# Transformer forward pass with embedding, lattice and causal attention, and experts

A Trainium2 kernel in raw Bass, and a series of changes to it. Each change is traced through the code, then its result is given.

The kernel runs four stages in order, `embed`, `lattice`, `causal` and `experts`, and the residual `hres` stays in SBUF across them. `lattice` takes 64 pairs of batch and head through a software pipeline: each iteration has `STEPS` = 44 steps and serves up to three heads at once, each 44 steps further along than the next. The tensor engine writes scores and transposed weights into seven PSUM banks, which `score_bank`, `gauss_bank` and `sine_bank` share. Scalar, vector and gpsimd work on them through SBUF rings such as `work`, `sinb`, `mag` and `wgt`. Semaphores that count finished tiles order the engines' writes, reads and reuse of the banks and slots.

## The inputs

The reference program's inputs, by name, type and shape:

~~~text
x: int32 [8, 1024]
L0_tok_turns: float32 [50257, 4]
L0_tok_poly_coeffs: float32 [4, 5, 64]
L0_attn_Wq: float32 [64, 512]
L0_attn_bq: float32 [512]
L0_attn_Wk: float32 [64, 512]
L0_attn_bk: float32 [512]
L0_attn_Wv: float32 [64, 512]
L0_attn_bv: float32 [512]
L0_attn_Wo: float32 [512, 64]
L0_attn_bo: float32 [64]
L0_ffn_ln1_w: float32 [64]
L0_ffn_ln2_w: float32 [64]
L0_ffn_wq: float32 [64, 64]
L0_ffn_wk: float32 [32, 64]
L0_ffn_wv: float32 [32, 64]
L0_ffn_wo: float32 [64, 64]
L0_ffn_router_w: float32 [8, 64]
L0_ffn_w1: float32 [8, 170, 64]
L0_ffn_w2: float32 [8, 64, 170]
L0_ffn_w3: float32 [8, 170, 64]
~~~

## The kernel

This version passes the check below. Parts that the changes do not touch are left out, as marked.

~~~python
import math
from contextlib import ExitStack
import concourse.bass as bass
from concourse import mybir
ALU = mybir.AluOpType
ACT = mybir.ActivationFunctionType
AX = mybir.AxisListType.X
F32 = mybir.dt.float32
BF16 = mybir.dt.bfloat16
I32 = mybir.dt.int32
P = 128
B, S, D = 8, 1024, 64
NT = B * S // P
TB = S // P
VOCAB, TURNS, DEGS = 50257, 4, 5
H = 8
NHEADS = B * H
PHI = (1.0 + math.sqrt(5.0)) / 2.0
C1 = PHI * math.sqrt(2.0) * 51.85
C2 = math.pi / PHI
ROUND = 1.5 * 2.0 ** 23
QSCALE = 1618.0 / (8.0 * 3.0)
EXPSCALE = 3.0 / (1618.0 * PHI * PHI)
TURN = C1 / (2.0 * math.pi)
EPS = 1e-5
def wait(eng, s, v):
    if not isinstance(v, int) or v > 0:
        eng.wait_ge(s, v)
def held(eng, s, v):
    if not isinstance(v, int) or v > 0:
        eng.wait_ge(s, v)
        eng.nop(nofuse=True)
def embed(nc, ident, hres, xT_dram, wvo, ids, turns, coeffs, Wv, bv, Wo, bo):
    with ExitStack() as ctx:
        def sb(name, shape, dt=F32):
            return ctx.enter_context(nc.sbuf_tensor(name, shape, dt))
        def sem(name):
            return ctx.enter_context(nc.semaphore(name))
# ... lines 39 to 63 left out
        ps_a = ctx.enter_context(nc.psum_tensor("ps_a", [P, 2, 512], F32))
        ps_e = ctx.enter_context(nc.psum_tensor("ps_e", [P, 2, 512], F32))
        ps_x = ctx.enter_context(nc.psum_tensor("ps_x", [P, 2, 1024], F32))
# ... lines 67 to 77 left out
        def _(sp):
            sp.dma_start(ids_i[:], ids.rearrange("b (t p) -> (b t) p", p=P)).then_inc(ids_in, 16)
            sp.dma_start(wv1[0:D, :], Wv).then_inc(w_in, 16)
            sp.dma_start(wv1[D:D + 1, :], bv.rearrange("(a n) -> a n", a=1)).then_inc(w_in, 16)
            sp.dma_start(wo_h[:], Wo.rearrange("(h d) o -> d h o", d=D)).then_inc(w_in, 16)
            sp.dma_start(bo_all[:], bo.partition_broadcast(P)).then_inc(w_in, 16)
            sp.wait_ge(zeroed, 2)
            for j in range(4):
                sp.dma_start(coef4[32 * j:32 * j + TURNS * DEGS, j * D:(j + 1) * D],
                             coeffs.rearrange("t d o -> (t d) o")).then_inc(coef_in, 16)
            for b in range(B):
                sp.wait_ge(nT_sb, b + 1)
                sp.dma_start(xT_dram[:, b * S:(b + 1) * S], xT[:, b % 2, :]).then_inc(nT_out[b % 2], 16)
            for n in nT_out:
                sp.wait_ge(n, 16 * B // 2)
        @block.gpsimd
        def _(pool):
            nc.gpsimd.memset(coef4[:], 0.0).then_inc(zeroed, 1)
            nc.gpsimd.memset(pw[:], 0.0).then_inc(zeroed, 1)
            pool.wait_ge(idx_ok, 1)
            for t in range(NT):
                nc.gpsimd.indirect_dma_start(
                    out=base[:, t, :], out_offset=None, in_=turns[:, :],
                    in_offset=bass.IndirectOffsetOnAxis(ap=idx[:, t:t + 1], axis=0)).then_inc(got, 16)
        @block.scalar
        def _(act):
            act.wait_ge(got, 16 * NT)
            nc.scalar.activation(mag[:], base[:], ACT.Abs).then_inc(magn, 1)
            nc.scalar.activation(sgn[:], base[:], ACT.Sign).then_inc(magn, 1)
            for g in range(NT // 4):
                act.wait_ge(pT, g + 1)
                if g >= 2:
                    act.wait_ge(emb, g - 1)
                nc.scalar.activation(pwT[:, g % 2, :], ps_a[:, g % 2, 0:P], ACT.Copy).then_inc(pT_sb, 1)
            act.wait_ge(wT, 1)
            nc.scalar.activation(wvT[:, 0:4, :], ps_x[0:D, 0, 0:4 * (D + 1)].rearrange("p (h c) -> p h c", h=4),
                                 ACT.Copy).then_inc(wT_sb, 1)
            nc.scalar.activation(wvT[:, 4:8, :], ps_x[0:D, 1, 0:4 * (D + 1)].rearrange("p (h c) -> p h c", h=4),
                                 ACT.Copy).then_inc(wT_sb, 1)
            act.wait_ge(wm, 1)
            nc.scalar.activation(wvo[:], ps_a[0:D + 1, 0, :], ACT.Copy).then_inc(wm_sb, 1)
            act.wait_ge(ln, 3)
            nc.scalar.activation(sq[:], cen[:], ACT.Square).then_inc(sqd, 1)
            act.wait_ge(ln, 5)
            nc.scalar.activation(std[:], var[:], ACT.Sqrt).then_inc(rooted, 1)
            for b in range(B):
                act.wait_ge(nT, b + 1)
                if b >= 2:
                    act.wait_ge(nT_out[b % 2], 16 * (b // 2))
                nc.scalar.activation(xT[:, b % 2, :], ps_x[0:D, b % 2, :], ACT.Copy).then_inc(nT_sb, 1)
        @block.vector
        def _(dve):
# ... lines 130 to 133 left out
            dve.wait_ge(magn, 2)
            nc.vector.tensor_scalar(rnd[:], mag[:], ROUND, -ROUND, ALU.add, ALU.add).then_inc(trunc, 1)
            dve.wait_ge(trunc, 1)
            nc.vector.tensor_tensor(over[:], rnd[:], mag[:], ALU.is_gt).then_inc(trunc, 1)
# ... lines 138 to 152 left out
            dve.wait_ge(emb_sb, NT // 8)
            nc.vector.tensor_reduce(s1[:], hres[:], AX, ALU.add).then_inc(ln, 1)
            dve.wait_ge(ln, 1)
            nc.vector.tensor_scalar(mean[:], s1[:], 1.0 / D, None, ALU.mult).then_inc(ln, 1)
            dve.wait_ge(ln, 2)
            nc.vector.tensor_tensor(cen[:], hres[:], mean[:].unsqueeze(2).to_broadcast([P, NT, D]),
# ... lines 159 to 162 left out
            dve.wait_ge(sqd, 1)
            nc.vector.tensor_reduce(s2[:], sq[:], AX, ALU.add).then_inc(ln, 1)
            dve.wait_ge(ln, 4)
            nc.vector.tensor_scalar(var[:], s2[:], 1.0 / D, EPS, ALU.mult, ALU.add).then_inc(ln, 1)
            dve.wait_ge(rooted, 1)
            nc.vector.reciprocal(rstd[:], std[:]).then_inc(ln, 1)
# ... lines 169 to 210 left out
def lattice(nc, ident, hres, xT_dram, wvo, Wq, bq, Wk, bk):
    RING = 8
    with ExitStack() as ctx:
        def sb(name, shape, dt=F32):
            return ctx.enter_context(nc.sbuf_tensor(name, shape, dt))
        def sem(name):
            return ctx.enter_context(nc.semaphore(name))
# ... lines 218 to 226 left out
        nturn = sb("nturn", [P, TB, S], BF16)
        ag = sb("ag", [P, 2 * TB, 512])
        work = sb("work", [P, RING, 512])
        sinb = sb("sinb", [P, RING, 512])
        mx = sb("mx", [P, 2, 2 * TB])
        nb = sb("nb", [P, 2, TB])
        ssum = sb("ssum", [P, TB])
        rs = sb("rs", [P, TB])
        negI = sb("negI", [P, P], BF16)
        halfpi = sb("halfpi", [P, 1])
        banks = ctx.enter_context(nc.psum_tensor("banks", [P, 7, 512], F32))
        outp = ctx.enter_context(nc.psum_tensor("outp", [P, 512], F32))
        names = ("consts loadq loadv projd qk_sb vald v_sb qk mags rounded kept factor filtered bias expd "
                 "recip weights weights2 turned xpose squared gauss agd cosd acd nned sined tmul summed av outd").split()
        (consts, loadq, loadv, projd, qk_sb, vald, v_sb, qk, mags, rounded, kept, factor, filtered, bias,
         expd, recip, weights, weights2, turned, xpose, squared, gauss, agd, cosd, acd, nned, sined, tmul, summed,
         av, outd) = (sem("l_" + n) for n in names)
        NTILE = 2 * TB
        NX = 2 * NTILE
        STEPS = 44
        SCORE = [5, 7, 9, 11] + list(range(12, 24))
        ABS, RND, KEEP, FACT, FILT = (1, 1, 2, 2, 3)
        PROJ, VAL = 18, 25 + STEPS
        EXP = STEPS + 3
        GAUSS = STEPS + 12
        SINE = STEPS + 28
        AV = [SINE + 6 + 8 * k // 5 for k in range(NTILE)]
        OUT = AV[-1] + 1
        EV = 2
        PACE = 2
        TURNS = EXP + 3
        DVE_ROWS = (TB // 2 - 1, TB - 1)
        block = ctx.enter_context(nc.Block())
        def over_heads(eng, iteration):
            iteration(0, 0)
            iteration(1, 1)
            with eng.Fori(1, NHEADS // 2 - 1) as i:
                iteration(2 * i, 0)
                iteration(2 * i + 1, 1)
            for t in range(NHEADS - 2, NHEADS + 2):
                iteration(t, t % 2)
        def stages(t, par, s):
            for stage in (2, 1, 0):
                g = t - stage
                if not isinstance(g, int) or 0 <= g < NHEADS:
                    yield g, (par - stage) % 2, s + STEPS * stage
        def score_bank(n):
            return banks[:, n % 4]
        def gauss_bank(d):
            return banks[:, 4 + d % 3]
        def sine_bank(k):
            return banks[:, 3 + k % 4]
        @block.sync
        def _(sp):
            def tokens(t):
                return xT_dram[:, bass.ds((t // H) * S, S)]
            def load_q(t):
                wait(sp, projd, 2 * t)
                h = t % H
                sp.dma_start(xq[0:D, :], tokens(t)).then_inc(loadq, 16)
                sp.dma_start(wqk[0:D, 0:D], Wq[:, bass.ds(h * D, D)]).then_inc(loadq, 16)
                sp.dma_start(wqk[0:D, D:P], Wk[:, bass.ds(h * D, D)]).then_inc(loadq, 16)
                sp.dma_start(wqk[D:D + 1, 0:D], bq.rearrange("(a n) -> a n", a=1)[:, bass.ds(h * D, D)]).then_inc(loadq, 16)
                sp.dma_start(wqk[D:D + 1, D:P], bk.rearrange("(a n) -> a n", a=1)[:, bass.ds(h * D, D)]).then_inc(loadq, 16)
            def load_v(t):
                wait(sp, vald, t)
                sp.dma_start(xv[0:D, :], tokens(t)).then_inc(loadv, 16)
            load_q(0)
            load_q(1)
            load_v(0)
            with sp.Fori(2, NHEADS) as t:
                load_q(t)
                load_v(t - 1)
            load_v(NHEADS - 1)
        @block.gpsimd
        def _(pool):
            nc.gpsimd.memset(xq[D:D + 1, :], 1.0).then_inc(consts, 1)
            pool.wait_ge(consts, 1)
            nc.gpsimd.memset(xv[D:D + 1, :], 1.0).then_inc(consts, 1)
            pool.wait_ge(consts, 2)
            nc.gpsimd.memset(negI[:], 0.0).then_inc(consts, 1)
            pool.wait_ge(consts, 3)
            nc.gpsimd.affine_select(out=negI[:], in_=negI[:], compare_op=ALU.not_equal, fill=-1.0,
                                    base=0, pattern=[[-1, P]], channel_multiplier=1).then_inc(consts, 1)
            nc.gpsimd.memset(halfpi[:], math.pi / 2).then_inc(consts, 1)
            pool.wait_ge(consts, 5)
            nc.gpsimd.memset(qT[D:P], 0.0).then_inc(consts, 1)
            pool.wait_ge(consts, 6)
            nc.gpsimd.memset(kT[D:P], 0.0).then_inc(consts, 1)
            def iteration(t, par):
                for s in range(STEPS):
                    for g, p, a in stages(t, par, s):
                        k = a - SINE - 5
                        if 0 <= k < NTILE:
                            wait(pool, tmul, NTILE * g + k + 1)
                            nc.gpsimd.tensor_tensor(sinb[:, k % RING], sinb[:, k % RING], work[:, k % RING],
                                                    ALU.add).then_inc(summed, 1)
                        j = a - EXP - 1
                        if 0 <= j < TB and j not in DVE_ROWS:
                            held(pool, recip, TB * g + j + 1)
                            nc.gpsimd.tensor_scalar(att[:, p, j], att[:, p, j], rs[:, j:j + 1], TURN,
                                                    ALU.mult, ALU.mult).then_inc(weights, 1)
                        if a - FACT in SCORE:
                            n = SCORE.index(a - FACT)
                            held(pool, kept, NTILE * g + n + 1)
                            nc.gpsimd.tensor_scalar(wgt[:, n % 4], wgt[:, n % 4], 1.0, PHI,
                                                    ALU.mult, ALU.add).then_inc(factor, 1)
            over_heads(pool, iteration)
        @block.scalar
        def _(act):
            act.wait_ge(consts, 7)
            def projections(g, p, c):
                wait(act, projd, 2 * g + c + 1)
                if c == 0:
                    wait(act, qk, NTILE * (g - 1))
                cols = slice(c * 512, (c + 1) * 512)
                nc.scalar.activation(qT[0:D, p, cols], outp[0:D], ACT.Copy, scale=QSCALE).then_inc(qk_sb, 1)
                nc.scalar.activation(kT[0:D, p, cols], outp[D:P], ACT.Copy).then_inc(qk_sb, 1)
            projections(0, 0, 0)
            projections(0, 0, 1)
            def iteration(t, par):
                for s in range(STEPS):
                    for c in range(2):
                        if s == PROJ + EV + 2 * c and (not isinstance(t, int) or t + 1 < NHEADS):
                            projections(t + 1, 1 - par, c)
                    for g, p, a in stages(t, par, s):
                        if a == VAL + EV:
                            wait(act, vald, g + 1)
                            wait(act, av, NTILE * g)
                            nc.scalar.activation(vo[:], outp[:].rearrange("p (t d) -> p t d", d=D),
                                                 ACT.Copy, scale=1.0 / TURN).then_inc(v_sb, 1)
                        j = a - EXP
                        if 0 <= j < TB:
                            wait(act, bias, TB * g + j + 1)
                            nc.scalar.activation(att[:, p, j], att[:, p, j], ACT.Exp,
                                                 bias=nb[:, p, j:j + 1], scale=EXPSCALE,
                                                 accum_out=ssum[:, j:j + 1]).then_inc(expd, 1)
                        k = a - SINE - 1
                        if 0 <= k < NTILE:
                            wait(act, xpose, NX * g + NTILE + k + 1)
                            if k < RING:
                                wait(act, agd, NTILE * (g + 1) - RING + k + 1)
                            else:
                                wait(act, summed, NTILE * g + k - RING + 1)
                            nc.scalar.activation(work[:, k % RING], sine_bank(k), ACT.Sin,
                                                 bias=halfpi[:, 0:1], scale=-C2 / TURN).then_inc(cosd, 1)
                        k = a - SINE - 3
                        if 0 <= k < NTILE:
                            wait(act, nned, NTILE * g + k + 1)
                            nc.scalar.activation(sine_bank(k), sine_bank(k), ACT.Sin,
                                                 scale=2.0 * math.pi * (1.0 - 2.0 ** -22)).then_inc(sined, 1)
                    for g, p, a in stages(t, par, s):
                        d = a - GAUSS - 1
                        if 0 <= d < NTILE:
                            wait(act, xpose, NX * g + d + 1)
                            if d < RING:
                                wait(act, summed, NTILE * g - RING + d + 1)
                            else:
                                wait(act, agd, NTILE * g + d - RING + 1)
                            nc.scalar.activation(work[:, d % RING], gauss_bank(d), ACT.Square,
                                                 scale=1.0 / TURN).then_inc(squared, 1)
                    for g, p, a in stages(t, par, s):
                        if a - ABS in SCORE:
                            n = SCORE.index(a - ABS)
                            wait(act, qk, NTILE * g + n + 1)
                            wait(act, kept, NTILE * g + n - 3)
                            nc.scalar.activation(mag[:, n % 4], score_bank(n), ACT.Abs).then_inc(mags, 1)
                    for g, p, a in stages(t, par, s):
                        d = a - GAUSS - 1
                        if 0 <= d < NTILE:
                            wait(act, squared, NTILE * g + d + 1)
                            nc.scalar.activation(work[:, d % RING], work[:, d % RING], ACT.Exp,
                                                 scale=-1.0 / PHI).then_inc(gauss, 1)
            over_heads(act, iteration)
        @block.vector
        def _(dve):
            def iteration(t, par):
                for s in range(STEPS):
                    for g, p, a in stages(t, par, s):
                        k = a - SINE - 2
                        if 0 <= k < NTILE:
                            wait(dve, cosd, NTILE * g + k + 1)
                            nc.vector.tensor_tensor(work[:, k % RING], sine_bank(k), work[:, k % RING],
                                                    ALU.mult).then_inc(acd, 1)
                        k = a - SINE - 4
                        if 0 <= k < NTILE:
                            wait(dve, sined, NTILE * g + k + 1)
                            wait(dve, av, NTILE * g + k - RING + 1)
                            nc.vector.tensor_tensor(sinb[:, k % RING], sine_bank(k), ag[:, k],
                                                    ALU.mult).then_inc(tmul, 1)
                        if a == OUT:
                            wait(dve, av, NTILE * (g + 1))
                            hv = hres[:, bass.ds((g // H) * TB, TB), :]
                            nc.vector.tensor_tensor(hv, outp[:].rearrange("p (t d) -> p t d", d=D), hv,
                                                    ALU.add).then_inc(outd, 1)
                        j = a - EXP - 1
                        if 0 <= j < TB:
                            wait(dve, expd, TB * g + j + 1)
                            nc.vector.reciprocal(rs[:, j:j + 1], ssum[:, j:j + 1]).then_inc(recip, 1)
                        if a - RND in SCORE:
                            n = SCORE.index(a - RND)
                            wait(dve, mags, NTILE * g + n + 1)
                            wait(dve, filtered, NTILE * g + n - 3)
                            nc.vector.tensor_scalar(wgt[:, n % 4], mag[:, n % 4], 1.0 / 6.0, ROUND,
                                                    ALU.add, ALU.add).then_inc(rounded, 1)
                        if a - KEEP in SCORE:
                            n = SCORE.index(a - KEEP)
                            wait(dve, rounded, NTILE * g + n + 1)
                            nc.vector.scalar_tensor_tensor(wgt[:, n % 4], wgt[:, n % 4], ROUND, mag[:, n % 4],
                                                           ALU.subtract, ALU.is_gt).then_inc(kept, 1)
                    for g, p, a in stages(t, par, s):
                        d = a - GAUSS - 2
                        if 0 <= d < NTILE:
                            wait(dve, gauss, NTILE * g + d + 1)
                            nc.vector.tensor_tensor(ag[:, d], gauss_bank(d), work[:, d % RING],
                                                    ALU.mult).then_inc(agd, 1)
                        j = a - EXP - 1
                        if j in DVE_ROWS:
                            wait(dve, recip, TB * g + j + 1)
                            nc.vector.tensor_scalar(att[:, p, j], att[:, p, j], rs[:, j:j + 1], TURN,
                                                    ALU.mult, ALU.mult).then_inc(weights2, 1)
                        j = a - TURNS
                        if 0 <= j < TB:
# ... lines 450 to 454 left out
                            nc.vector.tensor_scalar(nturn[:, j], att[:, p, j], ROUND, -ROUND,
                                                    ALU.add, ALU.add).then_inc(turned, 1)
                    for g, p, a in stages(t, par, s):
                        if a - FILT in SCORE:
                            n = SCORE.index(a - FILT)
                            u, c = n // 2, n % 2
                            wait(dve, factor, NTILE * g + n + 1)
                            wait(dve, filtered, NTILE * g + n)
                            wait(dve, xpose, NX * (g - 1))
                            dve.nop(nofuse=True)
                            nc.vector.tensor_tensor_reduce(
                                att[:, p, u, c * 512:(c + 1) * 512], wgt[:, n % 4], score_bank(n), 1.0,
                                mx[:, p, n - 1:n] if c else -3.0e38, ALU.mult, ALU.max,
                                mx[:, p, n:n + 1]).then_inc(filtered, 1)
                        if a - FILT - 1 in SCORE and SCORE.index(a - FILT - 1) % 2 == 1:
                            n = SCORE.index(a - FILT - 1)
                            u = n // 2
                            wait(dve, filtered, NTILE * g + n + 1)
                            nc.vector.tensor_scalar(nb[:, p, u:u + 1], mx[:, p, n:n + 1], -EXPSCALE, None,
                                                    ALU.mult).then_inc(bias, 1)
            over_heads(dve, iteration)
        @block.tensor
        def _(pe):
            pe.wait_ge(consts, 7)
            def project(g, c):
                wait(pe, loadq, 80 * (g + 1))
                if c == 0:
                    wait(pe, outd, g - 2)
                else:
                    wait(pe, qk_sb, 4 * g + 2)
                nc.tensor.matmul(outp[:], wqk[:], xq[:, c * 512:(c + 1) * 512], start=True, stop=True).then_inc(projd, 1)
            project(0, 0)
            project(0, 1)
            def fill(g, p, bank, kt, half):
                wait(pe, weights, (TB - 2) * g + (TB // 2 - 1) * (half + 1))
                wait(pe, weights2, 2 * g + half + 1)
                for i in range(4):
                    mm = nc.tensor.matmul(bank[:, i * P:(i + 1) * P],
                                          att[:, p, 4 * half + i, kt * P:(kt + 1) * P], ident[:],
                                          is_transpose=True, start=(i == 0), stop=(i == 3), skip_group_check=True)
                mm.then_inc(xpose, 1)
            def iteration(t, par):
                for s in range(STEPS):
                    for g, p, a in stages(t, par, s):
                        k = a - SINE - 3
                        if 0 <= k < NTILE:
# ... lines 501 to 503 left out
                            for i in range(4):
                                mm = nc.tensor.matmul(sine_bank(k)[:, i * P:(i + 1) * P],
                                                      nturn[:, 4 * half + i, kt * P:(kt + 1) * P], negI[:],
                                                      start=False, stop=True, skip_group_check=True)
                            mm.then_inc(nned, 1)
                        if a in SCORE:
                            n = SCORE.index(a)
                            if n < 2:
                                wait(pe, qk_sb, 4 * (g + 1))
                            wait(pe, filtered, NTILE * g + n - 3)
                            if n == 3:
                                wait(pe, tmul, NTILE * (g - 2) + 13)
                            nc.tensor.matmul(score_bank(n), qT[:, p, (n // 2) * P:(n // 2 + 1) * P],
                                             kT[:, p, (n % 2) * 512:(n % 2 + 1) * 512],
                                             start=True, stop=True).then_inc(qk, 1)
                        j = a - EXP - PACE
                        if 0 <= j < TB:
                            wait(pe, expd, TB * g + j + 1)
                        d = a - GAUSS
                        if 0 <= d < NTILE:
                            if d < 3:
                                wait(pe, tmul, NTILE * (g - 1) + 14 + d)
                            else:
                                wait(pe, agd, NTILE * g + d - 2)
                            fill(g, p, gauss_bank(d), d // 2, d % 2)
                        k = a - SINE
                        if 0 <= k < NTILE:
                            if k == 0:
                                last = isinstance(g, int) and g == NHEADS - 1
                                wait(pe, filtered, NTILE * (g + 1 if last else g + 2))
                            elif k < 4:
                                wait(pe, agd, NTILE * g + (16, 14, 15)[k - 1])
                            else:
                                wait(pe, tmul, NTILE * g + k - 3)
                            fill(g, p, sine_bank(k), k // 2, k % 2)
                        if a in AV:
                            k = AV.index(a)
                            wait(pe, summed, NTILE * g + k + 1)
                            if k == 0:
                                wait(pe, v_sb, g + 1)
                            kt, half = k // 2, k % 2
                            for i in range(4):
                                o = (4 * half + i) * D
                                mm = nc.tensor.matmul(outp[:, o:o + D], sinb[:, k % RING, i * P:(i + 1) * P],
                                                      vo[:, kt, :], start=(k == 0 and i == 0),
                                                      stop=(k >= NTILE - 2), skip_group_check=True)
                            mm.then_inc(av, 1)
                        if a == VAL:
                            wait(pe, loadv, 16 * (g + 1))
# ... lines 553 to 563 left out
NH, NKV, HD = 4, 2, 16
NE, HID = 8, 170
NC = -(-NE * HID // P)
PAIRS = [(e, j) for e in range(NE) for j in range(HID * e // P, (HID * (e + 1) - 1) // P + 1)]
LAG = 2
EPS_RMS = 1e-6
def causal(nc, ident, hres, x2, wqk4, wvT, woT, ln1, cosT, sinT):
    with ExitStack() as ctx:
        def sb(name, shape, dt=F32):
            return ctx.enter_context(nc.sbuf_tensor(name, shape, dt))
        UNITS = [(qt, h) for qt in range(TB) for h in range(NH)]
        NU = len(UNITS)
# ... lines 576 to 602 left out
        sc = ctx.enter_context(nc.psum_tensor("c_sc", [P, 2, S], F32))
        pt = ctx.enter_context(nc.psum_tensor("c_pt", [P, 3, 512], F32))
        yp = ctx.enter_context(nc.psum_tensor("c_yp", [P, 512], F32))
        names = ("w_in consts wmul ln sqd rooted scaled xT xT_sb proj cosd sind roped pt_done pt_sb sc_done vd v_sb "
                 "maxed expd yd summed spread recip ynorm wo_add").split()
        (w_in, consts, wmul, ln, sqd, rooted, scaled, xT, xT_sb, proj, cosd, sind, roped, pt_done, pt_sb, sc_done,
         vd, v_sb, maxed, expd, yd, summed, spread, recip, ynorm, wo_add) = (ctx.enter_context(nc.semaphore("c_" + n)) for n in names)
        TURN_AT, APPLY_AT = 2, 3
        NORM_AT = APPLY_AT
        YT_AT, WO_AT = APPLY_AT + 2, APPLY_AT + 4
        PIECES = {9: "x", 13: "p0", 15: "p1", 17: "p2", 19: "p3", 21: "v"}
        SEQUENCE = [x for n in range(NU) for x in [n] + ([PIECES[n]] if n in PIECES else [])]
        SLOT = {kind: i % 2 for i, kind in enumerate(PIECES.values())}
        assert all(SEQUENCE.index(kind) % 2 == s for kind, s in SLOT.items()) and len(SEQUENCE) % 2 == 0
        def score_slot(n):
            return SEQUENCE.index(n) % 2
        def parts(n):
            return UNITS[n][0] // 4 + 1
# ... lines 621 to 631 left out
        RING = uses(False, False)
        FIRST, LAST = uses(True, False), uses(False, True)
        NR = len(RING)
        SHORT = NR - len(FIRST)
# ... lines 636 to 640 left out
        def bank(b, what):
            k = use(b, what) if isinstance(b, int) else RING.index(what) + 1 - SHORT
            return pt[:, k % 3]
        def turned(b, n, g=None):
            g = parts(n) - 1 if g is None else g
            over = n + TURN_AT >= NU
            return (b + 1, ("g", n - NU, g)) if over else (b, ("g", n, g))
        def at(b, n, lag):
            return (b, n - lag) if n >= lag else (b - 1, n - lag + NU)
        def steps(b):
            return APPLY_AT + 5 if isinstance(b, int) and b == B else NU
        def pieces(b):
            return not isinstance(b, int) or b + 1 < B
        def exists(b):
            return not isinstance(b, int) or 0 <= b < B
# ... lines 656 to 664 left out
        def _(sp):
            for dst, src in ((wqk[:], wqk4), (wv[:], wvT), (wo[:], woT), (cs[:], cosT), (sn[:], sinT),
                             (lnw[:], ln1.rearrange("(p a) -> p a", a=1))):
                sp.dma_start(dst, src).then_inc(w_in, 16)
            sp.wait_ge(w_in, 96)
        @block.gpsimd
        def _(pool):
            for tile, fill, n in ((mask, -1e30, 0), (one, 1.0, 2)):
                nc.gpsimd.memset(tile[:], 0.0).then_inc(consts, 1)
                pool.wait_ge(consts, n + 1)
                nc.gpsimd.affine_select(out=tile[:], in_=tile[:],
                                        compare_op=ALU.is_ge if tile is mask else ALU.not_equal, fill=fill,
                                        base=0, pattern=[[-1, P]], channel_multiplier=1).then_inc(consts, 1)
            nc.gpsimd.memset(own[:], 1.0).then_inc(consts, 1)
            for n, (base, sign) in enumerate(((0, 1), (31, -1))):
                pool.wait_ge(consts, 5 + n)
                nc.gpsimd.affine_select(out=own[:], in_=own[:], compare_op=ALU.is_ge, fill=0.0, base=base,
                                        pattern=[[-32 * sign, NH]], channel_multiplier=sign).then_inc(consts, 1)
            pool.wait_ge(consts, 7)
            def rope(b, par):
                held(pool, sind, 2 * b + 1)
                nc.gpsimd.tensor_tensor(q_r[:], q_r[:], q_s[:], ALU.add).then_inc(summed, 1)
                held(pool, summed, b + 1)
                for h in range(NH):
                    nc.gpsimd.tensor_scalar(q_h[:, par, h], q_r[:], own[:, h:h + 1], 1.0,
                                            ALU.mult, ALU.mult).then_inc(spread, 1)
                held(pool, sind, 2 * b + 2)
                nc.gpsimd.tensor_tensor(k_r[:, par], k_r[:, par], k_s[:], ALU.add).then_inc(roped, 1)
            rope(0, 0)
            def body(b, par):
                if exists(b - 1):
                    held(pool, pt_sb, use(b, ("w",)))
                    xv = x2[:, bass.ds((b - 1) * TB, TB), :]
                    hv = hres[:, bass.ds((b - 1) * TB, TB), :]
                    nc.gpsimd.tensor_tensor(hv, hv, xv, ALU.add).then_inc(wo_add, 1)
                if pieces(b):
                    rope(b + 1, 1 - par)
            over_batches(pool, body)
# ... lines 703 to 717 left out
            def values_out(b, par):
                wait(act, vd, b + 1)
                nc.scalar.activation(v[:, par], sc[:, SLOT["v"], 0:TB * NKV * HD], ACT.Copy).then_inc(v_sb, 1)
# ... lines 721 to 738 left out
        def _(dve):
            dve.wait_ge(w_in, 96)
            nc.vector.tensor_scalar(wqk[:, 0:2], wqk[:, 0:2], lnw[:, 0:1], 1.0 / math.sqrt(HD),
                                    ALU.mult, ALU.mult).then_inc(wmul, 1)
            nc.vector.tensor_scalar(wqk[:, 2:4], wqk[:, 2:4], lnw[:, 0:1], None, ALU.mult).then_inc(wmul, 1)
            nc.vector.tensor_scalar(wv[:], wv[:], lnw[:, 0:1], None, ALU.mult).then_inc(wmul, 1)
            nc.vector.tensor_reduce(s1[:], hres[:], AX, ALU.add).then_inc(ln, 1)
            dve.wait_ge(ln, 1)
            nc.vector.tensor_scalar(mean[:], s1[:], 1.0 / D, None, ALU.mult).then_inc(ln, 1)
            dve.wait_ge(ln, 2)
            nc.vector.tensor_tensor(x2[:], hres[:], mean[:].unsqueeze(2).to_broadcast([P, NT, D]),
                                    ALU.subtract).then_inc(ln, 1)
            dve.wait_ge(sqd, 1)
            nc.vector.tensor_reduce(s2[:], sq[:], AX, ALU.add).then_inc(ln, 1)
            dve.wait_ge(ln, 4)
            nc.vector.tensor_scalar(var[:], s2[:], 1.0 / D, EPS, ALU.mult, ALU.add).then_inc(ln, 1)
            dve.wait_ge(rooted, 1)
            nc.vector.reciprocal(rstd[:], std[:]).then_inc(ln, 1)
# ... lines 757 to 759 left out
            dve.wait_ge(sqd, 2)
            nc.vector.tensor_reduce(s2[:], sq[:], AX, ALU.add).then_inc(ln, 1)
            dve.wait_ge(ln, 8)
            nc.vector.tensor_scalar(ms[:], s2[:], 1.0 / D, EPS_RMS, ALU.mult, ALU.add).then_inc(ln, 1)
            dve.wait_ge(rooted, 2)
            nc.vector.reciprocal(rinv[:], rms[:]).then_inc(ln, 1)
# ... lines 766 to 780 left out
            def body(b, par):
                for n in range(steps(b)):
# ... lines 783 to 813 left out
                    if n == WO_AT and exists(b - 1):
                        wait(dve, pt_done, use(b, ("w",)))
                        xv = x2[:, bass.ds((b - 1) * TB, TB), :]
                        nc.vector.tensor_tensor(xv, bank(b, ("w",)).rearrange("p (t d) -> p t d", d=D), xv,
                                                ALU.add).then_inc(pt_sb, 1)
            over_batches(dve, body)
        @block.tensor
        def _(pe):
            pe.wait_ge(wmul, 3)
            pe.wait_ge(consts, 7)
            def freed(b, item):
                if isinstance(item, int):
# ... lines 826 to 850 left out
            PREPARE = list(PIECES.values())
# ... lines 852 to 924 left out
def experts(nc, ident, hres, x3, router, w1T, w3T, w2T, ln2, out):
    with ExitStack() as ctx:
        def sb(name, shape, dt=F32):
            return ctx.enter_context(nc.sbuf_tensor(name, shape, dt))
# ... lines 929 to 952 left out
        hp = ctx.enter_context(nc.psum_tensor("e_hp", [P, 3, 2, 512], F32))
        op = ctx.enter_context(nc.psum_tensor("e_op", [P, 2, 512], F32))
        names = ("w_in ranked wmul rm sqd rooted scaled xTd xT_sb logit routed lexp hpd silud hhd opd woutd added "
                 "out_dma wsplit xsplit").split()
        (w_in, ranked, wmul, rm, sqd, rooted, scaled, xTd, xT_sb, logit, routed, lexp, hpd, silud, hhd, opd, woutd,
         added, out_dma, wsplit, xsplit) = (ctx.enter_context(nc.semaphore("e_" + n)) for n in names)
        NU = 2 * NC
        NR = 22
        DOWN = [2 * ((HID * (e + 1) - 1) // P) + 1 + LAG for e in range(NE)]
        WEIGH = [n + 1 for n in DOWN]
        PIECES = {4: "x", 8: "l"}
        SEQUENCE = [x for n in range(NU) for x in [n] + ([PIECES[n]] if n in PIECES else [])]
        SLOT = {x: i % 3 for i, x in enumerate(SEQUENCE)}
# ... lines 966 to 970 left out
        def exists(b):
            return not isinstance(b, int) or 0 <= b < B
        def steps(b):
            return max(WEIGH) % NU + 1 if isinstance(b, int) and b == B else NU
        def pieces(b):
            return not isinstance(b, int) or b + 1 < B
# ... lines 977 to 986 left out
        def _(sp):
            for dst, src in ((rt[:], router), (w1[0:D], w1T), (w1[D:P], w1T), (w3[0:D], w3T), (w3[D:P], w3T), (w2[:], w2T),
                             (lnw[0:D], ln2.rearrange("(p a) -> p a", a=1)), (lnw[D:P], ln2.rearrange("(p a) -> p a", a=1))):
                sp.dma_start(dst, src).then_inc(w_in, 16)
            sp.wait_ge(w_in, 128)
            def store(b):
                wait(sp, added, NE * (b + 1))
                sp.dma_start(out_v[bass.ds(b, 1)].rearrange("a p t d -> (a p) t d"),
                             hres[:, bass.ds(b * TB, TB), :]).then_inc(out_dma, 16)
            store(0)
            with sp.Fori(1, B) as b:
                store(b)
            sp.wait_ge(out_dma, 16 * B)
        @block.gpsimd
        def _(pool):
            nc.gpsimd.iota(rank_i[:], pattern=[[0, TB], [-1, NE]], base=NE, channel_multiplier=0).then_inc(ranked, 1)
            def add(b):
                for e in range(NE):
                    held(pool, woutd, NE * b + e + 1)
                    held(pool, added, NE * b + e)
                    hv = hres[:, bass.ds(b * TB, TB), :]
                    nc.gpsimd.tensor_tensor(hv, hv, wout[:, e % 2], ALU.add).then_inc(added, 1)
            add(0)
            with pool.Fori(1, B) as b:
                add(b)
        @block.scalar
        def _(act):
            nc.scalar.activation(sq[:], x3[:], ACT.Square).then_inc(sqd, 1)
            act.wait_ge(rm, 2)
            nc.scalar.activation(rms[:], ms[:], ACT.Sqrt).then_inc(rooted, 1)
            def tokens_out(b, par):
                wait(act, xTd, b + 1)
                wait(act, logit, b)
                wait(act, xsplit, 5 * b)
                nc.scalar.activation(xT[:], hp[:, SLOT["x"]].rearrange("p a n -> p (a n)"),
                                     ACT.Copy).then_inc(xT_sb, 1)
            def exponentials(b):
                wait(act, routed, NR * b + 2)
                nc.scalar.activation(prob[:], prob[:], ACT.Exp).then_inc(lexp, 1)
            tokens_out(0, 0)
            exponentials(0)
            def body(b, par):
                for n in range(steps(b)):
                    if exists(b):
                        wait(act, hpd, NU * b + n + 1)
                        wait(act, hhd, NU * b + n - 1)
                        nc.scalar.activation(sl[:, n % 2], hp[:, SLOT[n], 0], ACT.Silu).then_inc(silud, 1)
                    if pieces(b) and PIECES.get(n) == "x":
                        tokens_out(b + 1, 1 - par)
                    if pieces(b) and PIECES.get(n - 2) == "l":
                        exponentials(b + 1)
            over_batches(act, body)
        @block.vector
        def _(dve):
            dve.wait_ge(w_in, 128)
            nc.vector.tensor_scalar(rt[:], rt[:], lnw[0:D, 0:1], None, ALU.mult).then_inc(wmul, 1)
            for t in (w1, w3):
                nc.vector.tensor_scalar(t[:], t[:], lnw[:, 0:1], None, ALU.mult).then_inc(wmul, 1)
            dve.wait_ge(wmul, 3)
            up, low = slice(0, D), slice(D, P)
# ... lines 1047 to 1059 left out
            dve.wait_ge(sqd, 1)
            nc.vector.tensor_reduce(s2[:], sq[:], AX, ALU.add).then_inc(rm, 1)
            dve.wait_ge(rm, 1)
            nc.vector.tensor_scalar(ms[:], s2[:], 1.0 / D, EPS_RMS, ALU.mult, ALU.add).then_inc(rm, 1)
            dve.wait_ge(rooted, 1)
            nc.vector.reciprocal(rinv[:], rms[:]).then_inc(rm, 1)
# ... lines 1066 to 1085 left out
            V = nc.vector
            def wide(x):
                return x[:].unsqueeze(2).to_broadcast([P, TB, NE])
# ... lines 1089 to 1111 left out
            def choose_second(b):
                choose(b, 12, m2, hot2, c2)
# ... lines 1114 to 1226 left out
def tower(nc, a, out):
    with ExitStack() as ctx:
        ident = ctx.enter_context(nc.sbuf_tensor("ident", [P, P], F32))
        hres = ctx.enter_context(nc.sbuf_tensor("hres", [P, NT, D], F32))
        wvo = ctx.enter_context(nc.sbuf_tensor("wvo", [D + 1, H * D], F32))
        xT_dram = nc.dram_tensor("xT_dram", (D, B * S), F32, kind="Internal").ap()
        made = ctx.enter_context(nc.semaphore("made"))
        with nc.Block() as block:
            @block.gpsimd
            def _(pool):
                nc.gpsimd.memset(ident[:], 0.0).then_inc(made, 1)
                pool.wait_ge(made, 1)
                nc.gpsimd.affine_select(out=ident[:], in_=ident[:], compare_op=ALU.not_equal, fill=1.0,
                                        base=0, pattern=[[-1, P]], channel_multiplier=1).then_inc(made, 1)
                pool.wait_ge(made, 2)
        embed(nc, ident, hres, xT_dram, wvo, a["x"], a["L0_tok_turns"], a["L0_tok_poly_coeffs"],
              a["L0_attn_Wv"], a["L0_attn_bv"], a["L0_attn_Wo"], a["L0_attn_bo"])
        lattice(nc, ident, hres, xT_dram, wvo, a["L0_attn_Wq"], a["L0_attn_bq"], a["L0_attn_Wk"],
                a["L0_attn_bk"])
        x2 = ctx.enter_context(nc.sbuf_tensor("x2", [P, NT, D], F32))
        causal(nc, ident, hres, x2, a["wqk4"], a["wvT"], a["woT"], a["L0_ffn_ln1_w"], a["cosT"], a["sinT"])
        experts(nc, ident, hres, x2, a["routerT"], a["w1T"], a["w3T"], a["w2T"], a["L0_ffn_ln2_w"], out)
_INS = ["x", "L0_tok_turns", "L0_tok_poly_coeffs", "L0_attn_Wq", "L0_attn_bq", "L0_attn_Wk", "L0_attn_bk",
# ... lines 1250 to 1286 left out
def kernel(**inputs):
# ... lines 1288 to 1294 left out
    for name, a in given.items():
        a = _np.ascontiguousarray(a)
        arrays[f"in_{name}"] = a
        aps[name] = nc.dram_tensor(f"in_{name}", a.shape, _mybir.dt.from_np(a.dtype), kind="ExternalInput").ap()
    out = nc.dram_tensor("out", (B, S, D), _mybir.dt.float32, kind="ExternalOutput").ap()
# ... lines 1300 to 1303 left out
~~~

## The check

Each version is built for the chip and then run in the instruction-level simulator with its race detector on. The run must end, and the outputs must be finite and agree with the reference within bounds. A version can fail by a data race (a PSUM bank conflict among them), a semaphore race, a deadlock, NaN or inf, wrong values, a read of memory that it has not written, or a refusal by the build. The simulator fills memory that was never written with NaN and refuses most reads of bytes that still belong to an earlier tile.

## Change 1, to the kernel above

~~~diff
--- before.py
+++ after.py
@@ -334,7 +334,7 @@
             over_heads(pool, iteration)
         @block.scalar
         def _(act):
-            act.wait_ge(consts, 7)
+            act.wait_ge(consts, 8)
             def projections(g, p, c):
                 wait(act, projd, 2 * g + c + 1)
                 if c == 0:
~~~

The scalar engine's opening wait on consts is raised from 7 to 8, while the gpsimd block and the tensor engine's own wait stay unchanged. Two things are to be checked: whether the constants that the scalar engine reads, such as halfpi, are written before its first use of them, and whether the increments that gpsimd gives consts add up to 8.

The gpsimd block of `lattice` adds to `consts` with the memsets of `xq[D:D + 1, :]`, `xv[D:D + 1, :]` and `negI[:]`, the `affine_select` on `negI`, and the memsets of `halfpi[:]`, `qT[D:P]` and `kT[D:P]`. The write of `halfpi` is the fifth, and `pool.wait_ge(consts, 5)` follows it. A wait for a higher count cannot expose an unwritten `halfpi`, so the constants are safe.

These are seven increments of 1, after which gpsimd enters `over_heads`. `act.wait_ge(consts, 8)` asks for one more than their sum.

The tensor engine passes its own wait for 7, and `project(0, 0)` raises `projd` to 1. `project(0, 1)` then waits for `qk_sb` at 2, and both increments belong to the scalar engine's `projections(0, 0, 0)`, behind the blocked wait. Vector's first instruction wants `mags` at 1, which is scalar work. The first wait in gpsimd's loop wants `kept` at 1, which is vector work. Sync's `load_q(1)` wants `projd` at 2. All five engines are parked, and the run never ends.

Verdict: it deadlocks.

Result: the version deadlocked.

~~~text
DeadlockException: Deadlock detected!
simulate(): machine quiescent with 43 timeline(s) still parked — deadlock:
  core 0 I-1459: parked on SemWait { wait: SyncWait { sync_type: semaphore, id: 128, ant_name: Some("l_consts"), wait_mode: sem_ge_imm, wait_value: Some(8), wait_reg: None }, receive_overhead_ns: 4 }
  core 0 I-3204: parked on SemWait { wait: SyncWait { sync_type: semaphore, id: 136, ant_name: Some("l_mags"), wait_mode: sem_ge_imm, wait_value: Some(1), wait_reg: None }, receive_overhead_ns: 7 }
  core 0 I-3206: parked on DeviceAcquire { device: Engine { engine: DVE, component: WAIT_STAGE }, role: OTHER, parts: DeviceParts { mask: 65535, mode: 0 } }
  core 0 I-3208: parked on DeviceAcquire { device: Engine { engine: DVE, component: WAIT_STAGE }, role: OTHER, parts: DeviceParts { mask: 65535, mode: 0 } }
[cut]
~~~

## Change 2, to the kernel above

~~~diff
--- before.py
+++ after.py
@@ -326,11 +326,6 @@
                             held(pool, recip, TB * g + j + 1)
                             nc.gpsimd.tensor_scalar(att[:, p, j], att[:, p, j], rs[:, j:j + 1], TURN,
                                                     ALU.mult, ALU.mult).then_inc(weights, 1)
-                        if a - FACT in SCORE:
-                            n = SCORE.index(a - FACT)
-                            held(pool, kept, NTILE * g + n + 1)
-                            nc.gpsimd.tensor_scalar(wgt[:, n % 4], wgt[:, n % 4], 1.0, PHI,
-                                                    ALU.mult, ALU.add).then_inc(factor, 1)
             over_heads(pool, iteration)
         @block.scalar
         def _(act):
@@ -373,7 +368,8 @@
                         k = a - SINE - 3
                         if 0 <= k < NTILE:
                             wait(act, nned, NTILE * g + k + 1)
-                            nc.scalar.activation(sine_bank(k), sine_bank(k), ACT.Sin,
+                            wait(act, av, NTILE * g + k - RING + 1)
+                            nc.scalar.activation(sinb[:, k % RING], sine_bank(k), ACT.Sin,
                                                  scale=2.0 * math.pi * (1.0 - 2.0 ** -22)).then_inc(sined, 1)
                     for g, p, a in stages(t, par, s):
                         d = a - GAUSS - 1
@@ -411,8 +407,7 @@
                         k = a - SINE - 4
                         if 0 <= k < NTILE:
                             wait(dve, sined, NTILE * g + k + 1)
-                            wait(dve, av, NTILE * g + k - RING + 1)
-                            nc.vector.tensor_tensor(sinb[:, k % RING], sine_bank(k), ag[:, k],
+                            nc.vector.tensor_tensor(sinb[:, k % RING], sinb[:, k % RING], ag[:, k],
                                                     ALU.mult).then_inc(tmul, 1)
                         if a == OUT:
                             wait(dve, av, NTILE * (g + 1))
@@ -435,6 +430,11 @@
                             nc.vector.scalar_tensor_tensor(wgt[:, n % 4], wgt[:, n % 4], ROUND, mag[:, n % 4],
                                                            ALU.subtract, ALU.is_gt).then_inc(kept, 1)
                     for g, p, a in stages(t, par, s):
+                        if a - FACT in SCORE:
+                            n = SCORE.index(a - FACT)
+                            wait(dve, kept, NTILE * g + n + 1)
+                            nc.vector.tensor_scalar(wgt[:, n % 4], wgt[:, n % 4], PHI, None,
+                                                    ALU.add).then_inc(factor, 1)
                         d = a - GAUSS - 2
                         if 0 <= d < NTILE:
                             wait(dve, gauss, NTILE * g + d + 1)
@@ -512,7 +512,7 @@
                                 wait(pe, qk_sb, 4 * (g + 1))
                             wait(pe, filtered, NTILE * g + n - 3)
                             if n == 3:
-                                wait(pe, tmul, NTILE * (g - 2) + 13)
+                                wait(pe, sined, NTILE * (g - 2) + 13)
                             nc.tensor.matmul(score_bank(n), qT[:, p, (n // 2) * P:(n // 2 + 1) * P],
                                              kT[:, p, (n % 2) * 512:(n % 2 + 1) * 512],
                                              start=True, stop=True).then_inc(qk, 1)
@@ -522,7 +522,7 @@
                         d = a - GAUSS
                         if 0 <= d < NTILE:
                             if d < 3:
-                                wait(pe, tmul, NTILE * (g - 1) + 14 + d)
+                                wait(pe, sined, NTILE * (g - 1) + 14 + d)
                             else:
                                 wait(pe, agd, NTILE * g + d - 2)
                             fill(g, p, gauss_bank(d), d // 2, d % 2)
@@ -534,7 +534,7 @@
                             elif k < 4:
                                 wait(pe, agd, NTILE * g + (16, 14, 15)[k - 1])
                             else:
-                                wait(pe, tmul, NTILE * g + k - 3)
+                                wait(pe, sined, NTILE * g + k - 3)
                             fill(g, p, sine_bank(k), k // 2, k % 2)
                         if a in AV:
                             k = AV.index(a)
~~~

The PHI addition to wgt moves from gpsimd to vector, the second Sin writes sinb instead of its PSUM bank, and three tensor-engine waits take sined for tmul. Two things are to be checked: whether every read of a sine_bank is over once sined reaches the awaited count, and whether each sinb slot is free when the scalar engine writes it.

`sine_bank(k)` is read by the cosine, by vector's `acd` multiplication, and by the second Sin behind `wait(act, nned, NTILE * g + k + 1)`. The `nned` matmuls rewrite the bank, so the kernel above, which passes the race detector, already has the first two reads ahead of them. Vector's later multiplication now takes `sinb[:, k % RING]`, which makes the Sin the last reader. Count 13 is tile 12, on bank 3; 14 + d is tile 13 + d, on banks 4 to 6; k − 3 is tile k − 4, on the bank refilled. Every refill follows the last read.

With `RING` = 8, the scalar engine waits for `av` at 16g + k − 7, the matmuls of tile k − 8. Those waited on `summed`, and `summed` on `tmul`, so the slot's earlier users are done. The tightest case is tile 15: `AV[7]` is step SINE + 17 and its Sin is SINE + 18, so no circle forms.

The moved addition waits for `kept`, which vector has issued ahead of it, and raises `factor` one step before the filter waits for it.

Verdict: it passes the check.

Result: the version passed the check.

## Change 3, on top of change 2

~~~diff
--- before.py
+++ after.py
@@ -234,6 +234,7 @@
         rs = sb("rs", [P, TB])
         negI = sb("negI", [P, P], BF16)
         halfpi = sb("halfpi", [P, 1])
+        phi1 = sb("phi1", [P, 1])
         banks = ctx.enter_context(nc.psum_tensor("banks", [P, 7, 512], F32))
         outp = ctx.enter_context(nc.psum_tensor("outp", [P, 512], F32))
         names = ("consts loadq loadv projd qk_sb vald v_sb qk mags rounded kept factor filtered bias expd "
@@ -310,8 +311,10 @@
                                     base=0, pattern=[[-1, P]], channel_multiplier=1).then_inc(consts, 1)
             nc.gpsimd.memset(halfpi[:], math.pi / 2).then_inc(consts, 1)
             pool.wait_ge(consts, 5)
+            nc.gpsimd.memset(phi1[:], PHI).then_inc(consts, 1)
+            pool.wait_ge(consts, 6)
             nc.gpsimd.memset(qT[D:P], 0.0).then_inc(consts, 1)
-            pool.wait_ge(consts, 6)
+            pool.wait_ge(consts, 7)
             nc.gpsimd.memset(kT[D:P], 0.0).then_inc(consts, 1)
             def iteration(t, par):
                 for s in range(STEPS):
@@ -329,7 +332,7 @@
             over_heads(pool, iteration)
         @block.scalar
         def _(act):
-            act.wait_ge(consts, 7)
+            act.wait_ge(consts, 8)
             def projections(g, p, c):
                 wait(act, projd, 2 * g + c + 1)
                 if c == 0:
@@ -388,6 +391,12 @@
                             wait(act, kept, NTILE * g + n - 3)
                             nc.scalar.activation(mag[:, n % 4], score_bank(n), ACT.Abs).then_inc(mags, 1)
                     for g, p, a in stages(t, par, s):
+                        if a - FACT in SCORE:
+                            n = SCORE.index(a - FACT)
+                            wait(act, kept, NTILE * g + n + 1)
+                            nc.scalar.activation(wgt[:, n % 4], wgt[:, n % 4], ACT.Identity,
+                                                 bias=phi1[:, 0:1], scale=1.0).then_inc(factor, 1)
+                    for g, p, a in stages(t, par, s):
                         d = a - GAUSS - 1
                         if 0 <= d < NTILE:
                             wait(act, squared, NTILE * g + d + 1)
@@ -430,11 +439,6 @@
                             nc.vector.scalar_tensor_tensor(wgt[:, n % 4], wgt[:, n % 4], ROUND, mag[:, n % 4],
                                                            ALU.subtract, ALU.is_gt).then_inc(kept, 1)
                     for g, p, a in stages(t, par, s):
-                        if a - FACT in SCORE:
-                            n = SCORE.index(a - FACT)
-                            wait(dve, kept, NTILE * g + n + 1)
-                            nc.vector.tensor_scalar(wgt[:, n % 4], wgt[:, n % 4], PHI, None,
-                                                    ALU.add).then_inc(factor, 1)
                         d = a - GAUSS - 2
                         if 0 <= d < NTILE:
                             wait(dve, gauss, NTILE * g + d + 1)
@@ -475,7 +479,7 @@
             over_heads(dve, iteration)
         @block.tensor
         def _(pe):
-            pe.wait_ge(consts, 7)
+            pe.wait_ge(consts, 8)
             def project(g, c):
                 wait(pe, loadq, 80 * (g + 1))
                 if c == 0:
~~~

The PHI addition to wgt moves from vector to the scalar engine, with a new phi1 tile as bias and the consts waits raised to 8. Two things are to be checked: whether consts reaches 8 only after phi1 and the other constants are written, and whether the scalar engine's wait on kept is met without vector waiting on later scalar work.

gpsimd now adds to `consts` for `xq`, `xv`, `negI` twice, `halfpi`, `phi1`, `qT` and `kT`: eight times. Its waits for 5, 6 and 7 stand before the memsets of `phi1`, `qT` and `kT`. The Trainium skill's page "PSUM — Partial Sum Buffer" states that an increment attached to an engine instruction fires on completion. Count 8 therefore comes after all eight writes, and `phi1` holds PHI when either wait for 8 passes.

For a score tile at step S, scalar's Abs stands at S + 1 and the Identity at S + 2. Vector rounds at S + 1, raises `kept` at S + 2 and waits for `factor` at S + 3. For tile 0 these steps are 6, 7 and 8. If vector rounds the next tile in the step of `kept`, it needs that tile's `mags`; the Abs loop precedes the Identity loop within a scalar step, so that Abs is ahead in scalar's queue.

Vector's waits on `cosd`, `sined`, `expd` and `gauss` each count scalar work placed one step earlier. None of these waits points at later scalar work, and the Identity computes `wgt` + PHI in place.

Verdict: it passes the check.

Result: the version passed the check.

## Change 4, to the kernel above

~~~diff
--- before.py
+++ after.py
@@ -373,7 +373,8 @@
                         k = a - SINE - 3
                         if 0 <= k < NTILE:
                             wait(act, nned, NTILE * g + k + 1)
-                            nc.scalar.activation(sine_bank(k), sine_bank(k), ACT.Sin,
+                            wait(act, av, NTILE * g + k - RING + 1)
+                            nc.scalar.activation(sinb[:, k % RING], sine_bank(k), ACT.Sin,
                                                  scale=2.0 * math.pi * (1.0 - 2.0 ** -22)).then_inc(sined, 1)
                     for g, p, a in stages(t, par, s):
                         d = a - GAUSS - 1
~~~

The second Sin activation now writes its result to the sinb ring, after a wait on av, instead of back into sine_bank(k). Two things are to be checked: whether the sinb slot has been read by its earlier users when the activation writes it, and whether the multiplication that increments tmul takes its sine from the buffer where the activation leaves it.

The new wait asks for `av` at `NTILE * g + k - RING + 1`, which with `RING` = 8 counts the value matmuls of tile k − 8, the earlier tile of slot k % 8. Those matmuls wait on `summed`, and gpsimd's addition waits on `tmul`. All earlier users of the slot have finished, so the Sin writes a free slot.

Vector's multiplication is unchanged: it writes `sinb[:, k % RING]` from `sine_bank(k)` and `ag[:, k]`. It waits for `sined`, then reads a bank into which the Sin no longer writes. The bank holds what the `nned` matmuls left: the transposed weights in turns, minus the rounded `nturn` through `negI`, a fraction f between −0.5 and 0.5. Refills of the bank wait on `tmul`, so f is still there. The product lands on the slot where the sine lies and overwrites it unread.

`sinb` becomes f·ag where sin(2πf)·ag is due; at f = 0.25 the factor is 0.25 instead of 1. The value matmuls sum this into `outp`, and `hres` carries it to the output. Every read is ordered and initialised, so only the values are wrong.

Verdict: it gives wrong values.

Result: the version gave wrong values.

~~~text
output 0 (8, 1024, 64): relative error 6.095e-02 (under 2e-2 is asked for); farthest at (7, 1018, 17): 6.610189914703369 for -12.840932846069336
~~~

## Change 5, on top of change 3

~~~diff
--- before.py
+++ after.py
@@ -526,7 +526,7 @@
                         d = a - GAUSS
                         if 0 <= d < NTILE:
                             if d < 3:
-                                wait(pe, sined, NTILE * (g - 1) + 14 + d)
+                                wait(pe, tmul, NTILE * (g - 1) + 14 + d)
                             else:
                                 wait(pe, agd, NTILE * g + d - 2)
                             fill(g, p, gauss_bank(d), d // 2, d % 2)
@@ -538,7 +538,7 @@
                             elif k < 4:
                                 wait(pe, agd, NTILE * g + (16, 14, 15)[k - 1])
                             else:
-                                wait(pe, sined, NTILE * g + k - 3)
+                                wait(pe, tmul, NTILE * g + k - 3)
                             fill(g, p, sine_bank(k), k // 2, k % 2)
                         if a in AV:
                             k = AV.index(a)
~~~

Two tensor-engine waits that guard fill, one before gauss_bank(d) and one before sine_bank(k), count tmul instead of sined. Two things are to be checked: whether tmul at those counts implies that the Sin activation has read the bank being refilled, and whether tmul can reach them without needing work that the tensor engine issues later.

Vector's multiplication that raises `tmul` stands behind `wait(dve, sined, NTILE * g + k + 1)`, so a `tmul` count includes the Sin of the same tile. Before `gauss_bank(d)`, 16(g − 1) + 14 + d means tile 13 + d of the previous head, on banks 4, 5 and 6 for d = 0, 1 and 2, the very banks refilled. Before `sine_bank(k)`, 16g + k − 3 means tile k − 4, on the same bank 3 + k % 4. In both cases the Sin has finished with the bank.

The fill of `sine_bank(k)` stands at tensor step SINE + k. Tile k − 4 needs its `nned` matmuls, at tensor step SINE + k − 1, and its Sin, at scalar step SINE + k − 1. Vector, just ahead of that multiplication, serves `acd` for tile k − 2, whose fill is tensor step SINE + k − 2. All of this tensor work precedes the wait.

For d < 3 the fill is step 12 + d of its iteration. The previous head's tile 13 + d is multiplied at 89 + d, which is step 1 + d of the same iteration. Both counts are reached without later tensor work.

Verdict: it passes the check.

Result: the version passed the check.
